# A change to a kernel

A Trainium2 kernel in raw Bass. Each change is traced through the code before it is run; then its result is given, and at the end why.

## The kernel

This version passes the check below.

~~~python
from contextlib import ExitStack
import concourse.bass as bass
from concourse import mybir
F32 = mybir.dt.float32
I32 = mybir.dt.int32
ALU = mybir.AluOpType
ACT = mybir.ActivationFunctionType
P = 128
DMA = 16
TILES_PER_TURN = 2
GROUP = 4
QUADS = 4
def dlrm_tower(nc, x_t, ids, tables, w1, b1, w2, b2, w3, y_out):
    B, F = ids.shape
    D = x_t.shape[0]
    NF = F + 1
    H1, H2 = w1.shape[1], w2.shape[1]
    N1, N2 = H1 // P, H2 // P
    TILES = B // P
    TURNS = TILES // TILES_PER_TURN
    HALF = 2 * P
    GROUPS = [list(range(f, min(f + GROUP, F))) for f in range(0, F, GROUP)]
    NG = len(GROUPS)
    BANK_SAMPLES = P // 2
    ROUNDS = BANK_SAMPLES // QUADS
    assert D == P and TILES % TILES_PER_TURN == 0 and NG % 2 == 1
    assert ROUNDS * F * 4 <= 2048
    pair_row = [sum(F - r for r in range(i)) for i in range(F)]
    PAIRS = F * NF // 2
    k_rows = [min(P, PAIRS - k) for k in range(0, PAIRS, P)]
    KZ = len(k_rows)
    z_moves = []
    for i in range(F):
        at, j, end = pair_row[i], i, F
        while j < end:
            n = min(end - j, P - at % P)
            z_moves.append((i, j, n, at // P, at % P))
            at, j = at + n, j + n
    with ExitStack() as ctx:
        def sb(name, shape, dt=F32):
            return ctx.enter_context(nc.sbuf_tensor(name, shape, dt))
        def psum(name, shape):
            return ctx.enter_context(nc.psum_tensor(name, shape, F32))
        def sem(name):
            return ctx.enter_context(nc.semaphore(name))
        identity = sb("identity", [P, P])
        x_sb = sb("x_sb", [P, B])
        idx_all = sb("idx_all", [P, TILES, F], I32)
        idx = sb("idx", [P, TILES_PER_TURN, F], I32)
        rows = sb("rows", [P, TILES_PER_TURN, F, D])
        emb = sb("emb", [P, TILES_PER_TURN, P, NF])
        dots = sb("dots", [F, F, HALF])
        z = sb("z", [P, KZ, HALF])
        w1_sb = sb("w1_sb", [P, KZ + 1, H1])
        w2_sb = sb("w2_sb", [P, N1, H2])
        w3_sb = sb("w3_sb", [P, N2])
        b1_sb = sb("b1_sb", [P, N1])
        b2_sb = sb("b2_sb", [P, N2])
        h1 = sb("h1", [P, N1, HALF])
        h2 = sb("h2", [P, N2, HALF])
        y_sb = sb("y_sb", [1, B])
        turned = [psum(f"turned{i}", [P, 512]) for i in range(2)]
        dot_ps = [psum(f"dot_ps{i}", [P, 512]) for i in range(2)]
        h1_ps = psum("h1_ps", [P, N1, HALF])
        h2_ps = psum("h2_ps", [P, N2, HALF])
        y_ps = psum("y_ps", [P, 512])
        weights_in = sem("weights_in")
        x_in = sem("x_in")
        identity_zero = sem("identity_zero")
        identity_ready = sem("identity_ready")
        idx_in = sem("idx_in")
        idx_ready = sem("idx_ready")
        rows_in = [[sem(f"rows_in{u}_{g}") for g in range(NG)] for u in range(TILES_PER_TURN)]
        pool_steps = sem("pool_steps")
        sp_steps = sem("sp_steps")
        turned_full = sem("turned_full")
        emb_act = sem("emb_act")
        emb_dve = sem("emb_dve")
        emb_x = sem("emb_x")
        dots_full = [sem(f"dots_full{k}") for k in range(2)]
        dots_act = sem("dots_act")
        dots_dve = sem("dots_dve")
        z_in = sem("z_in")
        h1_full = sem("h1_full")
        h1_ready = sem("h1_ready")
        h2_full = sem("h2_full")
        h2_ready = sem("h2_ready")
        y_full = sem("y_full")
        y_ready = sem("y_ready")
        y_stored = sem("y_stored")
        def count(value):
            return not isinstance(value, int) or value > 0
        def tiles_before(turn, u):
            return turn * TILES_PER_TURN + u
        def groups_before(turn, u, g):
            return turn * (TILES_PER_TURN * NG) + (u * NG + g)
        def even_groups_before(turn, u, g):
            return turn * (TILES_PER_TURN * NG // 2) + (u * NG + g + 1) // 2
        def odd_groups_before(turn, u, g):
            return turn * (TILES_PER_TURN * NG // 2) + (u * NG + g) // 2
        def is_even(u, g):
            return (u * NG + g) % 2 == 0
        block = ctx.enter_context(nc.Block())
        @block.sync
        def _(sp):
            def move_pairs(half):
                sp.wait_ge(dots_act, half * 2 + 2)
                sp.wait_ge(dots_dve, half * 2 + 2)
                sp.sem_inc(sp_steps, 1)
                if count(half):
                    sp.wait_ge(h1_full, half * N1)
                for i, j, n, chunk, row in z_moves:
                    sp.dma_start(z[row:row + n, chunk, :], dots[i:i + 1, j:j + n, :]).then_inc(z_in, DMA)
            sp.dma_start(idx_all[:, :, :], ids.rearrange("(t p) f -> p t f", p=P)).then_inc(idx_in, DMA)
            sp.dma_start(x_sb[:, :], x_t).then_inc(x_in, DMA)
            for c, k in enumerate(k_rows):
                sp.dma_start(w1_sb[0:k, c, :], w1[c * P:c * P + k, :]).then_inc(weights_in, DMA)
            sp.dma_start(w1_sb[:, KZ, :], w1[PAIRS:PAIRS + D, :]).then_inc(weights_in, DMA)
            sp.dma_start(w2_sb[:, :, :], w2.rearrange("(c p) n -> p c n", p=P)).then_inc(weights_in, DMA)
            sp.dma_start(w3_sb[:, :], w3).then_inc(weights_in, DMA)
            sp.dma_start(b1_sb[:, :], b1).then_inc(weights_in, DMA)
            sp.dma_start(b2_sb[:, :], b2).then_inc(weights_in, DMA)
            move_pairs(0)
            with sp.Fori(1, TURNS) as turn:
                move_pairs(turn)
            sp.wait_ge(y_ready, B // HALF)
            sp.dma_start(y_out, y_sb[:, :]).then_inc(y_stored, DMA)
            sp.wait_ge(y_stored, DMA)
        WEIGHTS = DMA * (KZ + 1 + 4)
        @block.gpsimd
        def _(pool):
            pool.memset(identity[:, :], 0.0).then_inc(identity_zero, 1)
            pool.wait_ge(identity_zero, 1)
            pool.affine_select(out=identity[:, :], in_=identity[:, :], compare_op=ALU.not_equal, fill=1.0,
                               base=0, pattern=[[-1, P]], channel_multiplier=1).then_inc(identity_ready, 1)
            def gather(turn, u):
                if count(turn):
                    pool.wait_ge(turned_full, groups_before(turn - 1, u, NG))
                    pool.sem_inc(pool_steps, 1)
                pool.tensor_copy(idx[:, u, :], idx_all[:, tiles_before(turn, u), :]).then_inc(idx_ready, 1)
                for g, group in enumerate(GROUPS):
                    if g == 0:
                        pool.wait_ge(idx_ready, tiles_before(turn, u) + 1)
                    if count(turn):
                        pool.wait_ge(turned_full, groups_before(turn - 1, u, g) + 1)
                    pool.sem_inc(pool_steps, 1)
                    for f in group:
                        pool.indirect_dma_start(
                            out=rows[:, u, f, :], out_offset=None, in_=tables[f],
                            in_offset=bass.IndirectOffsetOnAxis(ap=idx[:, u, f:f + 1], axis=0),
                        ).then_inc(rows_in[u][g], DMA)
            pool.wait_ge(idx_in, DMA)
            for u in range(TILES_PER_TURN):
                gather(0, u)
            with pool.Fori(1, TURNS) as turn:
                for u in range(TILES_PER_TURN):
                    gather(turn, u)
        @block.tensor
        def _(pe):
            def transpose_tile(turn, u):
                for g, group in enumerate(GROUPS):
                    pe.wait_ge(rows_in[u][g], turn * (DMA * len(group)) + DMA * len(group))
                    if is_even(u, g):
                        bank, taken, before = turned[0], emb_act, even_groups_before(turn, u, g)
                    else:
                        bank, taken, before = turned[1], emb_dve, odd_groups_before(turn, u, g)
                    if count(before):
                        pe.wait_ge(taken, before)
                    for n, f in enumerate(group):
                        last = pe.transpose(bank[:, n * P:(n + 1) * P], rows[:, u, f, :], identity[:, :])
                    last.then_inc(turned_full, 1)
            def dot_tile(turn, u):
                pe.wait_ge(emb_act, even_groups_before(turn, u, NG))
                pe.wait_ge(emb_dve, odd_groups_before(turn, u, NG))
                pe.wait_ge(emb_x, tiles_before(turn, u) + 1)
                for k, taken in enumerate((dots_act, dots_dve)):
                    before = tiles_before(turn, u)
                    if count(before):
                        pe.wait_ge(taken, before)
                    for r in range(ROUNDS):
                        for a in range(QUADS):
                            s = k * BANK_SAMPLES + r * QUADS + a
                            last = pe.matmul(dot_ps[k][32 * a:32 * a + F, r * F:(r + 1) * F],
                                             emb[:, u, s, 0:F], emb[:, u, s, 1:NF], start=True, stop=True)
                    last.then_inc(dots_full[k], 1)
            def mlp(half):
                pe.wait_ge(z_in, half * (DMA * len(z_moves)) + DMA * len(z_moves))
                for n in range(N1):
                    for c, k in enumerate(k_rows):
                        pe.matmul(h1_ps[:, n, :], w1_sb[0:k, c, n * P:(n + 1) * P], z[0:k, c, :],
                                  start=c == 0, stop=False)
                    pe.matmul(h1_ps[:, n, :], w1_sb[:, KZ, n * P:(n + 1) * P],
                              x_sb[:, bass.ds(half * HALF, HALF)], start=False, stop=True).then_inc(h1_full, 1)
                for n in range(N2):
                    for c in range(N1):
                        if n == 0:
                            pe.wait_ge(h1_ready, half * N1 + c + 1)
                        last = pe.matmul(h2_ps[:, n, :], w2_sb[:, c, n * P:(n + 1) * P], h1[:, c, :],
                                         start=c == 0, stop=c == N1 - 1)
                    last.then_inc(h2_full, 1)
                for c in range(N2):
                    pe.wait_ge(h2_ready, half * N2 + c + 1)
                    last = pe.matmul(y_ps[0:1, 0:HALF], w3_sb[:, c:c + 1], h2[:, c, :],
                                     start=c == 0, stop=c == N2 - 1)
                last.then_inc(y_full, 1)
            pe.wait_ge(identity_ready, 1)
            for u in range(TILES_PER_TURN):
                transpose_tile(0, u)
                dot_tile(0, u)
            pe.wait_ge(weights_in, WEIGHTS)
            pe.wait_ge(x_in, DMA)
            with pe.Fori(1, TURNS) as turn:
                transpose_tile(turn, 0)
                dot_tile(turn, 0)
                mlp(turn - 1)
                transpose_tile(turn, 1)
                dot_tile(turn, 1)
            mlp(TURNS - 1)
        def copy_group(eng, copy, turn, u, g, done):
            eng.wait_ge(turned_full, groups_before(turn, u, g) + 1)
            if g < 2:
                if count(turn):
                    eng.wait_ge(dots_full[1], tiles_before(turn - 1, u) + 1)
            group = GROUPS[g]
            source = turned[0 if is_even(u, g) else 1][:, 0:len(group) * P].rearrange("d (f s) -> d f s", s=P)
            target = emb[:, u, :, group[0]:group[-1] + 1].rearrange("d s f -> d f s")
            copy(target, source).then_inc(done, 1)
        def copy_dots(eng, copy, turn, u, k, done):
            tile = tiles_before(turn, u)
            eng.wait_ge(dots_full[k], tile + 1)
            if u % 2 == 0 and count(turn):
                eng.wait_ge(z_in, turn * (DMA * len(z_moves)))
            first = (u % 2) * P + k * BANK_SAMPLES
            for a in range(QUADS):
                source = dot_ps[k][32 * a:32 * a + F, 0:ROUNDS * F].rearrange("i (r j) -> i j r", j=F)
                target = dots[:, :, first + a:first + BANK_SAMPLES:QUADS]
                last = copy(target, source)
            last.then_inc(done, 1)
        @block.scalar
        def _(act):
            def copy(target, source):
                return act.activation(target, source, ACT.Copy)
            def tile(turn, u):
                for g in range(NG):
                    if is_even(u, g):
                        copy_group(act, copy, turn, u, g, emb_act)
                copy_dots(act, copy, turn, u, 0, dots_act)
            def mlp(half):
                for n in range(N1):
                    act.wait_ge(h1_full, half * N1 + n // 2 * 2 + 2)
                    act.activation(h1[:, n, :], h1_ps[:, n, :], ACT.Relu,
                                   bias=b1_sb[:, n:n + 1]).then_inc(h1_ready, 1)
                for n in range(N2):
                    act.wait_ge(h2_full, half * N2 + n // 2 * 2 + 2)
                    act.activation(h2[:, n, :], h2_ps[:, n, :], ACT.Relu,
                                   bias=b2_sb[:, n:n + 1]).then_inc(h2_ready, 1)
                act.wait_ge(y_full, half + 1)
                act.activation(y_sb[:, bass.ds(half * HALF, HALF)], y_ps[0:1, 0:HALF], ACT.Copy).then_inc(y_ready, 1)
            for u in range(TILES_PER_TURN):
                tile(0, u)
            act.wait_ge(weights_in, WEIGHTS)
            with act.Fori(1, TURNS) as turn:
                tile(turn, 0)
                mlp(turn - 1)
                tile(turn, 1)
            mlp(TURNS - 1)
        @block.vector
        def _(dve):
            def copy(target, source):
                return dve.tensor_copy(target, source)
            def tile(turn, u):
                if count(turn):
                    dve.wait_ge(dots_full[1], tiles_before(turn - 1, u) + 1)
                copy(emb[:, u, :, F], x_sb[:, bass.ds(tiles_before(turn, u) * P, P)]).then_inc(emb_x, 1)
                for g in range(NG):
                    if not is_even(u, g):
                        copy_group(dve, copy, turn, u, g, emb_dve)
                copy_dots(dve, copy, turn, u, 1, dots_dve)
            dve.wait_ge(x_in, DMA)
            for u in range(TILES_PER_TURN):
                tile(0, u)
            with dve.Fori(1, TURNS) as turn:
                for u in range(TILES_PER_TURN):
                    tile(turn, u)
def kernel(**inputs):
    import numpy as np
    import concourse.bacc as bacc
    from concourse.bass_utils import run_bass_kernel_spmd
    n_tables = np.asarray(inputs["ids"]).shape[1]
    names = [f"tbl_{f}" for f in range(n_tables)]
    arrays = {name: np.ascontiguousarray(inputs[name]) for name in names + ["ids", "W_top1", "W_top2"]}
    arrays["x_t"] = np.ascontiguousarray(np.asarray(inputs["r_dense_x"]).T)
    arrays["b1"] = np.ascontiguousarray(np.asarray(inputs["b_top1"]).reshape(-1, P).T)
    arrays["b2"] = np.ascontiguousarray(np.asarray(inputs["b_top2"]).reshape(-1, P).T)
    arrays["w3"] = np.ascontiguousarray(np.asarray(inputs["W_top3"]).reshape(-1, P).T)
    arrays = {f"in_{name}": a for name, a in arrays.items()}
    nc = bacc.Bacc("TRN2", target_bir_lowering=False, num_devices=1)
    d = {name: nc.dram_tensor(name, a.shape, mybir.dt.from_np(a.dtype), kind="ExternalInput").ap()
         for name, a in arrays.items()}
    n_samples = arrays["in_ids"].shape[0]
    y = nc.dram_tensor("y", (1, n_samples), F32, kind="ExternalOutput").ap()
    dlrm_tower(nc, d["in_x_t"], d["in_ids"], [d[f"in_{name}"] for name in names], d["in_W_top1"], d["in_b1"],
               d["in_W_top2"], d["in_b2"], d["in_w3"], y)
    r = run_bass_kernel_spmd(nc, [arrays], core_ids=[0])
    return np.asarray(r.results[0]["y"]).reshape(n_samples, 1)
~~~

## The check

Each version is built for the chip and then run in the instruction-level simulator with its race detector on. The run must end, and the outputs must be finite and agree with the reference within bounds. A version can fail by a data race, a semaphore race, a deadlock, NaN or inf, wrong values, a read of memory that it has not written, or a refusal by the build. The simulator fills memory that was never written with NaN and refuses most reads of bytes that still belong to an earlier tile.

## Change 1, to the kernel above

~~~diff
--- before.py
+++ after.py
@@ -2,29 +2,44 @@
 import concourse.bass as bass
 from concourse import mybir
 F32 = mybir.dt.float32
+F32R = mybir.dt.float32r
 I32 = mybir.dt.int32
 ALU = mybir.AluOpType
 ACT = mybir.ActivationFunctionType
 P = 128
 DMA = 16
-TILES_PER_TURN = 2
+LOOKED_UP = 7
+TILES_PER_TURN = 4
+ROW_SLOTS = 2
 GROUP = 4
 QUADS = 4
-def dlrm_tower(nc, x_t, ids, tables, w1, b1, w2, b2, w3, y_out):
-    B, F = ids.shape
+ONEHOT_SLOTS = 4
+def features_by_way(table_rows):
+    by_size = sorted(range(len(table_rows)), key=lambda f: (table_rows[f], f))
+    looked_up = sorted(by_size[:LOOKED_UP])
+    return [f for f in range(len(table_rows)) if f not in looked_up], looked_up
+def dlrm_tower(nc, x_t, ids, ids_looked, gathered, looked, w1, b1, w2, b2, w3, y_out):
+    B = ids.shape[0]
     D = x_t.shape[0]
+    NGATHER, NLOOK = len(gathered), len(looked)
+    F = NGATHER + NLOOK
     NF = F + 1
     H1, H2 = w1.shape[1], w2.shape[1]
     N1, N2 = H1 // P, H2 // P
     TILES = B // P
     TURNS = TILES // TILES_PER_TURN
+    TURN = TILES_PER_TURN * P
     HALF = 2 * P
-    GROUPS = [list(range(f, min(f + GROUP, F))) for f in range(0, F, GROUP)]
+    GROUPS = [list(range(f, min(f + GROUP, NGATHER))) for f in range(0, NGATHER, GROUP)]
     NG = len(GROUPS)
     BANK_SAMPLES = P // 2
     ROUNDS = BANK_SAMPLES // QUADS
-    assert D == P and TILES % TILES_PER_TURN == 0 and NG % 2 == 1
-    assert ROUNDS * F * 4 <= 2048
+    TABLE_P = 125
+    CHUNKS = looked[0][1].shape[0] // TABLE_P
+    ONEHOTS = NLOOK * CHUNKS
+    assert D == P and TILES_PER_TURN == 4 and TILES % TILES_PER_TURN == 0 and NG % 2 == 1
+    assert ROUNDS * F * 4 <= 2048 and CHUNKS % ONEHOT_SLOTS == 0
+    assert all(table.shape[0] == TABLE_P * CHUNKS for _, table in looked)
     pair_row = [sum(F - r for r in range(i)) for i in range(F)]
     PAIRS = F * NF // 2
     k_rows = [min(P, PAIRS - k) for k in range(0, PAIRS, P)]
@@ -44,33 +59,52 @@
         def sem(name):
             return ctx.enter_context(nc.semaphore(name))
         identity = sb("identity", [P, P])
-        x_sb = sb("x_sb", [P, B])
+        x_sb = sb("x_sb", [P, 2, HALF])
         idx_all = sb("idx_all", [P, TILES, F], I32)
-        idx = sb("idx", [P, TILES_PER_TURN, F], I32)
-        rows = sb("rows", [P, TILES_PER_TURN, F, D])
+        idx = sb("idx", [P, ROW_SLOTS, F], I32)
+        rows = sb("rows", [P, ROW_SLOTS, NGATHER, D])
         emb = sb("emb", [P, TILES_PER_TURN, P, NF])
-        dots = sb("dots", [F, F, HALF])
+        dots = sb("dots", [P, F * HALF])
+        h1 = sb("h1", [P, N1 * HALF])
+        dots_ijs = dots[0:F, :].rearrange("i (j s) -> i j s", s=HALF)
+        h1_nb = h1[:, :].rearrange("p (n b) -> p n b", b=HALF)
         z = sb("z", [P, KZ, HALF])
         w1_sb = sb("w1_sb", [P, KZ + 1, H1])
         w2_sb = sb("w2_sb", [P, N1, H2])
         w3_sb = sb("w3_sb", [P, N2])
         b1_sb = sb("b1_sb", [P, N1])
         b2_sb = sb("b2_sb", [P, N2])
-        h1 = sb("h1", [P, N1, HALF])
         h2 = sb("h2", [P, N2, HALF])
-        y_sb = sb("y_sb", [1, B])
+        y_sb = sb("y_sb", [1, 2, HALF])
+        table_hi = sb("table_hi", [TABLE_P, NLOOK, CHUNKS * D], F32R)
+        table_lo = sb("table_lo", [TABLE_P, NLOOK, CHUNKS * D], F32R)
+        ids_sb = sb("ids_sb", [P, NLOOK, TURN], I32)
+        row_of = sb("row_of", [P, CHUNKS])
+        onehot = sb("onehot", [TABLE_P, ONEHOT_SLOTS, TURN], F32R)
+        fit = F * HALF // (CHUNKS * D)
+        raw = [(dots, k) if k < fit else (h1, k - fit) for k in range(NLOOK)]
+        raw = [where[0:TABLE_P, k * CHUNKS * D:(k + 1) * CHUNKS * D] for where, k in raw]
         turned = [psum(f"turned{i}", [P, 512]) for i in range(2)]
         dot_ps = [psum(f"dot_ps{i}", [P, 512]) for i in range(2)]
+        looked_ps = psum("looked_ps", [P, TURN])
         h1_ps = psum("h1_ps", [P, N1, HALF])
         h2_ps = psum("h2_ps", [P, N2, HALF])
-        y_ps = psum("y_ps", [P, 512])
+        y_ps = h1_ps[0:1, 0, :]
         weights_in = sem("weights_in")
-        x_in = sem("x_in")
+        x_in = [sem("x_in_even"), sem("x_in_odd")]
         identity_zero = sem("identity_zero")
         identity_ready = sem("identity_ready")
+        row_of_ready = sem("row_of_ready")
         idx_in = sem("idx_in")
         idx_ready = sem("idx_ready")
-        rows_in = [[sem(f"rows_in{u}_{g}") for g in range(NG)] for u in range(TILES_PER_TURN)]
+        rows_in = [[sem(f"rows_in{v}_{g}") for g in range(NG)] for v in range(ROW_SLOTS)]
+        table_in = [sem(f"table_in{k}") for k in range(NLOOK)]
+        hi_ready = sem("hi_ready")
+        lo_ready = sem("lo_ready")
+        ids_in = sem("ids_in")
+        onehot_ready = sem("onehot_ready")
+        onehot_used = sem("onehot_used")
+        looked_taken = sem("looked_taken")
         pool_steps = sem("pool_steps")
         sp_steps = sem("sp_steps")
         turned_full = sem("turned_full")
@@ -92,6 +126,8 @@
             return not isinstance(value, int) or value > 0
         def tiles_before(turn, u):
             return turn * TILES_PER_TURN + u
+        def halves_before(turn, u):
+            return turn * (TILES_PER_TURN // 2) + u // 2
         def groups_before(turn, u, g):
             return turn * (TILES_PER_TURN * NG) + (u * NG + g)
         def even_groups_before(turn, u, g):
@@ -103,6 +139,17 @@
         block = ctx.enter_context(nc.Block())
         @block.sync
         def _(sp):
+            def load_ids(turn):
+                if count(turn):
+                    sp.wait_ge(onehot_ready, turn * ONEHOTS)
+                    sp.sem_inc(sp_steps, 1)
+                sp.dma_start(ids_sb[:, :, :], ids_looked[:, bass.ds(turn * TURN, TURN)].partition_broadcast(P)) \
+                    .then_inc(ids_in, DMA)
+            def load_x(half, parity, wait=True):
+                if wait:
+                    sp.wait_ge(h1_full, (half - 1) * N1)
+                    sp.sem_inc(sp_steps, 1)
+                sp.dma_start(x_sb[:, parity, :], x_t[:, bass.ds(half * HALF, HALF)]).then_inc(x_in[parity], DMA)
             def move_pairs(half):
                 sp.wait_ge(dots_act, half * 2 + 2)
                 sp.wait_ge(dots_dve, half * 2 + 2)
@@ -110,9 +157,15 @@
                 if count(half):
                     sp.wait_ge(h1_full, half * N1)
                 for i, j, n, chunk, row in z_moves:
-                    sp.dma_start(z[row:row + n, chunk, :], dots[i:i + 1, j:j + n, :]).then_inc(z_in, DMA)
+                    sp.dma_start(z[row:row + n, chunk, :], dots_ijs[i:i + 1, j:j + n, :]).then_inc(z_in, DMA)
+            def store_y(half, parity):
+                sp.wait_ge(y_ready, half + 1)
+                sp.sem_inc(sp_steps, 1)
+                sp.dma_start(y_out[:, bass.ds(half * HALF, HALF)], y_sb[:, parity, :]).then_inc(y_stored, DMA)
             sp.dma_start(idx_all[:, :, :], ids.rearrange("(t p) f -> p t f", p=P)).then_inc(idx_in, DMA)
-            sp.dma_start(x_sb[:, :], x_t).then_inc(x_in, DMA)
+            load_ids(0)
+            load_x(0, 0, wait=False)
+            load_x(1, 1, wait=False)
             for c, k in enumerate(k_rows):
                 sp.dma_start(w1_sb[0:k, c, :], w1[c * P:c * P + k, :]).then_inc(weights_in, DMA)
             sp.dma_start(w1_sb[:, KZ, :], w1[PAIRS:PAIRS + D, :]).then_inc(weights_in, DMA)
@@ -122,10 +175,17 @@
             sp.dma_start(b2_sb[:, :], b2).then_inc(weights_in, DMA)
             move_pairs(0)
             with sp.Fori(1, TURNS) as turn:
-                move_pairs(turn)
-            sp.wait_ge(y_ready, B // HALF)
-            sp.dma_start(y_out, y_sb[:, :]).then_inc(y_stored, DMA)
-            sp.wait_ge(y_stored, DMA)
+                load_ids(turn)
+                load_x(turn * 2, 0)
+                store_y(turn * 2 - 2, 0)
+                move_pairs(turn * 2 - 1)
+                load_x(turn * 2 + 1, 1)
+                store_y(turn * 2 - 1, 1)
+                move_pairs(turn * 2)
+            store_y(TURNS * 2 - 2, 0)
+            move_pairs(TURNS * 2 - 1)
+            store_y(TURNS * 2 - 1, 1)
+            sp.wait_ge(y_stored, DMA * TURNS * 2)
         WEIGHTS = DMA * (KZ + 1 + 4)
         @block.gpsimd
         def _(pool):
@@ -133,22 +193,23 @@
             pool.wait_ge(identity_zero, 1)
             pool.affine_select(out=identity[:, :], in_=identity[:, :], compare_op=ALU.not_equal, fill=1.0,
                                base=0, pattern=[[-1, P]], channel_multiplier=1).then_inc(identity_ready, 1)
+            pool.iota(row_of[:, :], pattern=[[1, CHUNKS]], base=0, channel_multiplier=CHUNKS,
+                      allow_small_or_imprecise_dtypes=True).then_inc(row_of_ready, 1)
             def gather(turn, u):
-                if count(turn):
-                    pool.wait_ge(turned_full, groups_before(turn - 1, u, NG))
+                v = u % ROW_SLOTS
+                if count(groups_before(turn, u - ROW_SLOTS, NG)):
+                    pool.wait_ge(turned_full, groups_before(turn, u - ROW_SLOTS, NG))
                     pool.sem_inc(pool_steps, 1)
-                pool.tensor_copy(idx[:, u, :], idx_all[:, tiles_before(turn, u), :]).then_inc(idx_ready, 1)
+                pool.tensor_copy(idx[:, v, :], idx_all[:, tiles_before(turn, u), :]).then_inc(idx_ready, 1)
+                pool.wait_ge(idx_ready, tiles_before(turn, u) + 1)
+                pool.sem_inc(pool_steps, 1)
                 for g, group in enumerate(GROUPS):
-                    if g == 0:
-                        pool.wait_ge(idx_ready, tiles_before(turn, u) + 1)
-                    if count(turn):
-                        pool.wait_ge(turned_full, groups_before(turn - 1, u, g) + 1)
-                    pool.sem_inc(pool_steps, 1)
-                    for f in group:
+                    for n in group:
+                        feature, table = gathered[n]
                         pool.indirect_dma_start(
-                            out=rows[:, u, f, :], out_offset=None, in_=tables[f],
-                            in_offset=bass.IndirectOffsetOnAxis(ap=idx[:, u, f:f + 1], axis=0),
-                        ).then_inc(rows_in[u][g], DMA)
+                            out=rows[:, v, n, :], out_offset=None, in_=table,
+                            in_offset=bass.IndirectOffsetOnAxis(ap=idx[:, v, feature:feature + 1], axis=0),
+                        ).then_inc(rows_in[v][g], DMA)
             pool.wait_ge(idx_in, DMA)
             for u in range(TILES_PER_TURN):
                 gather(0, u)
@@ -157,9 +218,25 @@
                     gather(turn, u)
         @block.tensor
         def _(pe):
+            def look_up(turn):
+                for k in range(NLOOK):
+                    if count(turn * NLOOK + k):
+                        pe.wait_ge(looked_taken, turn * NLOOK + k)
+                    if isinstance(turn, int):
+                        pe.wait_ge(hi_ready, k + 1)
+                        pe.wait_ge(lo_ready, k + 1)
+                    for c in range(CHUNKS):
+                        slot = onehot[:, c % ONEHOT_SLOTS, :]
+                        pe.wait_ge(onehot_ready, turn * ONEHOTS + (k * CHUNKS + c + 1))
+                        pe.matmul(looked_ps[:, :], table_hi[:, k, c * D:(c + 1) * D], slot,
+                                  start=c == 0, stop=False)
+                        last = pe.matmul(looked_ps[:, :], table_lo[:, k, c * D:(c + 1) * D], slot,
+                                         start=False, stop=c == CHUNKS - 1)
+                        last.then_inc(onehot_used, 1)
             def transpose_tile(turn, u):
+                v = u % ROW_SLOTS
                 for g, group in enumerate(GROUPS):
-                    pe.wait_ge(rows_in[u][g], turn * (DMA * len(group)) + DMA * len(group))
+                    pe.wait_ge(rows_in[v][g], halves_before(turn, u) * (DMA * len(group)) + DMA * len(group))
                     if is_even(u, g):
                         bank, taken, before = turned[0], emb_act, even_groups_before(turn, u, g)
                     else:
@@ -167,9 +244,11 @@
                     if count(before):
                         pe.wait_ge(taken, before)
                     for n, f in enumerate(group):
-                        last = pe.transpose(bank[:, n * P:(n + 1) * P], rows[:, u, f, :], identity[:, :])
+                        last = pe.transpose(bank[:, n * P:(n + 1) * P], rows[:, v, f, :], identity[:, :])
                     last.then_inc(turned_full, 1)
             def dot_tile(turn, u):
+                if u == 0:
+                    pe.wait_ge(looked_taken, turn * NLOOK + NLOOK)
                 pe.wait_ge(emb_act, even_groups_before(turn, u, NG))
                 pe.wait_ge(emb_dve, odd_groups_before(turn, u, NG))
                 pe.wait_ge(emb_x, tiles_before(turn, u) + 1)
@@ -183,39 +262,44 @@
                             last = pe.matmul(dot_ps[k][32 * a:32 * a + F, r * F:(r + 1) * F],
                                              emb[:, u, s, 0:F], emb[:, u, s, 1:NF], start=True, stop=True)
                     last.then_inc(dots_full[k], 1)
-            def mlp(half):
+            def mlp(half, parity):
                 pe.wait_ge(z_in, half * (DMA * len(z_moves)) + DMA * len(z_moves))
                 for n in range(N1):
                     for c, k in enumerate(k_rows):
                         pe.matmul(h1_ps[:, n, :], w1_sb[0:k, c, n * P:(n + 1) * P], z[0:k, c, :],
                                   start=c == 0, stop=False)
-                    pe.matmul(h1_ps[:, n, :], w1_sb[:, KZ, n * P:(n + 1) * P],
-                              x_sb[:, bass.ds(half * HALF, HALF)], start=False, stop=True).then_inc(h1_full, 1)
+                    pe.matmul(h1_ps[:, n, :], w1_sb[:, KZ, n * P:(n + 1) * P], x_sb[:, parity, :],
+                              start=False, stop=True).then_inc(h1_full, 1)
                 for n in range(N2):
                     for c in range(N1):
                         if n == 0:
                             pe.wait_ge(h1_ready, half * N1 + c + 1)
-                        last = pe.matmul(h2_ps[:, n, :], w2_sb[:, c, n * P:(n + 1) * P], h1[:, c, :],
+                        last = pe.matmul(h2_ps[:, n, :], w2_sb[:, c, n * P:(n + 1) * P], h1_nb[:, c, :],
                                          start=c == 0, stop=c == N1 - 1)
                     last.then_inc(h2_full, 1)
                 for c in range(N2):
                     pe.wait_ge(h2_ready, half * N2 + c + 1)
-                    last = pe.matmul(y_ps[0:1, 0:HALF], w3_sb[:, c:c + 1], h2[:, c, :],
-                                     start=c == 0, stop=c == N2 - 1)
+                    last = pe.matmul(y_ps, w3_sb[:, c:c + 1], h2[:, c, :], start=c == 0, stop=c == N2 - 1)
                 last.then_inc(y_full, 1)
             pe.wait_ge(identity_ready, 1)
+            look_up(0)
             for u in range(TILES_PER_TURN):
                 transpose_tile(0, u)
                 dot_tile(0, u)
-            pe.wait_ge(weights_in, WEIGHTS)
-            pe.wait_ge(x_in, DMA)
+                if u == 0:
+                    pe.wait_ge(weights_in, WEIGHTS)
+                if u == 2:
+                    mlp(0, 0)
             with pe.Fori(1, TURNS) as turn:
-                transpose_tile(turn, 0)
-                dot_tile(turn, 0)
-                mlp(turn - 1)
-                transpose_tile(turn, 1)
-                dot_tile(turn, 1)
-            mlp(TURNS - 1)
+                look_up(turn)
+                for u in range(TILES_PER_TURN):
+                    transpose_tile(turn, u)
+                    dot_tile(turn, u)
+                    if u == 0:
+                        mlp(turn * 2 - 1, 1)
+                    if u == 2:
+                        mlp(turn * 2, 0)
+            mlp(TURNS * 2 - 1, 1)
         def copy_group(eng, copy, turn, u, g, done):
             eng.wait_ge(turned_full, groups_before(turn, u, g) + 1)
             if g < 2:
@@ -226,69 +310,114 @@
             target = emb[:, u, :, group[0]:group[-1] + 1].rearrange("d s f -> d f s")
             copy(target, source).then_inc(done, 1)
         def copy_dots(eng, copy, turn, u, k, done):
-            tile = tiles_before(turn, u)
-            eng.wait_ge(dots_full[k], tile + 1)
-            if u % 2 == 0 and count(turn):
-                eng.wait_ge(z_in, turn * (DMA * len(z_moves)))
+            eng.wait_ge(dots_full[k], tiles_before(turn, u) + 1)
+            half = halves_before(turn, u)
+            if u % 2 == 0 and count(half):
+                eng.wait_ge(z_in, half * (DMA * len(z_moves)))
             first = (u % 2) * P + k * BANK_SAMPLES
             for a in range(QUADS):
                 source = dot_ps[k][32 * a:32 * a + F, 0:ROUNDS * F].rearrange("i (r j) -> i j r", j=F)
-                target = dots[:, :, first + a:first + BANK_SAMPLES:QUADS]
+                target = dots_ijs[:, :, first + a:first + BANK_SAMPLES:QUADS]
                 last = copy(target, source)
             last.then_inc(done, 1)
         @block.scalar
         def _(act):
             def copy(target, source):
                 return act.activation(target, source, ACT.Copy)
+            def take_looked_up(turn):
+                for k in range(NLOOK):
+                    act.wait_ge(onehot_used, turn * ONEHOTS + (k + 1) * CHUNKS)
+                    if k == 0 and count(turn):
+                        act.wait_ge(dots_full[1], tiles_before(turn, 0))
+                    source = looked_ps[:, :].rearrange("d (u s) -> d u s", s=P)
+                    copy(emb[:, :, :, NGATHER + k], source).then_inc(looked_taken, 1)
             def tile(turn, u):
                 for g in range(NG):
                     if is_even(u, g):
                         copy_group(act, copy, turn, u, g, emb_act)
                 copy_dots(act, copy, turn, u, 0, dots_act)
-            def mlp(half):
+            def mlp(half, parity):
                 for n in range(N1):
-                    act.wait_ge(h1_full, half * N1 + n // 2 * 2 + 2)
-                    act.activation(h1[:, n, :], h1_ps[:, n, :], ACT.Relu,
+                    act.wait_ge(h1_full, half * N1 + (n // 2 * 2 + 2))
+                    act.activation(h1_nb[:, n, :], h1_ps[:, n, :], ACT.Relu,
                                    bias=b1_sb[:, n:n + 1]).then_inc(h1_ready, 1)
                 for n in range(N2):
-                    act.wait_ge(h2_full, half * N2 + n // 2 * 2 + 2)
+                    act.wait_ge(h2_full, half * N2 + (n // 2 * 2 + 2))
                     act.activation(h2[:, n, :], h2_ps[:, n, :], ACT.Relu,
                                    bias=b2_sb[:, n:n + 1]).then_inc(h2_ready, 1)
                 act.wait_ge(y_full, half + 1)
-                act.activation(y_sb[:, bass.ds(half * HALF, HALF)], y_ps[0:1, 0:HALF], ACT.Copy).then_inc(y_ready, 1)
+                if not isinstance(half, int) or half > 1:
+                    act.wait_ge(y_stored, (half - 1) * DMA)
+                act.activation(y_sb[:, parity, :], y_ps, ACT.Copy).then_inc(y_ready, 1)
+            for k, (_, table) in enumerate(looked):
+                act.dma_start(raw[k], table.rearrange("(p c) d -> p (c d)", c=CHUNKS)).then_inc(table_in[k], DMA)
+            for k in range(NLOOK):
+                act.wait_ge(table_in[k], DMA)
+                copy(table_hi[:, k, :], raw[k]).then_inc(hi_ready, 1)
+            take_looked_up(0)
             for u in range(TILES_PER_TURN):
                 tile(0, u)
-            act.wait_ge(weights_in, WEIGHTS)
+                if u == 0:
+                    act.wait_ge(weights_in, WEIGHTS)
+                if u == 2:
+                    mlp(0, 0)
             with act.Fori(1, TURNS) as turn:
-                tile(turn, 0)
-                mlp(turn - 1)
-                tile(turn, 1)
-            mlp(TURNS - 1)
+                take_looked_up(turn)
+                for u in range(TILES_PER_TURN):
+                    tile(turn, u)
+                    if u == 0:
+                        mlp(turn * 2 - 1, 1)
+                    if u == 2:
+                        mlp(turn * 2, 0)
+            mlp(TURNS * 2 - 1, 1)
         @block.vector
         def _(dve):
             def copy(target, source):
                 return dve.tensor_copy(target, source)
+            def make_onehots(turn):
+                dve.wait_ge(ids_in, turn * DMA + DMA)
+                for n in range(ONEHOTS):
+                    k, c = divmod(n, CHUNKS)
+                    if isinstance(turn, int) and c == 0:
+                        dve.wait_ge(hi_ready, k + 1)
+                        dve.tensor_tensor(table_lo[:, k, :], raw[k], table_hi[:, k, :].bitcast(F32),
+                                          ALU.subtract).then_inc(lo_ready, 1)
+                    if count(turn * ONEHOTS + (n + 1 - ONEHOT_SLOTS)):
+                        dve.wait_ge(onehot_used, turn * ONEHOTS + (n + 1 - ONEHOT_SLOTS))
+                    dve.tensor_scalar(onehot[:, c % ONEHOT_SLOTS, :], ids_sb[0:TABLE_P, k, :],
+                                      row_of[0:TABLE_P, c:c + 1], None, ALU.is_equal).then_inc(onehot_ready, 1)
             def tile(turn, u):
+                dve.wait_ge(x_in[u // 2], turn * DMA + DMA)
                 if count(turn):
                     dve.wait_ge(dots_full[1], tiles_before(turn - 1, u) + 1)
-                copy(emb[:, u, :, F], x_sb[:, bass.ds(tiles_before(turn, u) * P, P)]).then_inc(emb_x, 1)
+                copy(emb[:, u, :, F], x_sb[:, u // 2, (u % 2) * P:(u % 2 + 1) * P]).then_inc(emb_x, 1)
                 for g in range(NG):
                     if not is_even(u, g):
                         copy_group(dve, copy, turn, u, g, emb_dve)
                 copy_dots(dve, copy, turn, u, 1, dots_dve)
-            dve.wait_ge(x_in, DMA)
+            dve.wait_ge(row_of_ready, 1)
+            make_onehots(0)
             for u in range(TILES_PER_TURN):
                 tile(0, u)
             with dve.Fori(1, TURNS) as turn:
+                make_onehots(turn)
                 for u in range(TILES_PER_TURN):
                     tile(turn, u)
 def kernel(**inputs):
     import numpy as np
     import concourse.bacc as bacc
     from concourse.bass_utils import run_bass_kernel_spmd
-    n_tables = np.asarray(inputs["ids"]).shape[1]
+    ids = np.asarray(inputs["ids"])
+    n_samples, n_tables = ids.shape
     names = [f"tbl_{f}" for f in range(n_tables)]
-    arrays = {name: np.ascontiguousarray(inputs[name]) for name in names + ["ids", "W_top1", "W_top2"]}
+    arrays = {name: np.ascontiguousarray(inputs[name]) for name in names + ["ids", "W_top2"]}
+    gathered, looked_up = features_by_way([arrays[name].shape[0] for name in names])
+    order = gathered + looked_up + [n_tables]
+    row = {pair: n for n, pair in enumerate(zip(*np.triu_indices(n_tables + 1, k=1)))}
+    pairs = [row[min(a, b), max(a, b)] for i, a in enumerate(order) for b in order[i + 1:]]
+    w1 = np.asarray(inputs["W_top1"])
+    arrays["w1"] = np.ascontiguousarray(w1[np.array(pairs + list(range(len(pairs), w1.shape[0])))])
+    arrays["ids_looked"] = np.ascontiguousarray(ids.T[np.array(looked_up)])
     arrays["x_t"] = np.ascontiguousarray(np.asarray(inputs["r_dense_x"]).T)
     arrays["b1"] = np.ascontiguousarray(np.asarray(inputs["b_top1"]).reshape(-1, P).T)
     arrays["b2"] = np.ascontiguousarray(np.asarray(inputs["b_top2"]).reshape(-1, P).T)
@@ -297,9 +426,9 @@
     nc = bacc.Bacc("TRN2", target_bir_lowering=False, num_devices=1)
     d = {name: nc.dram_tensor(name, a.shape, mybir.dt.from_np(a.dtype), kind="ExternalInput").ap()
          for name, a in arrays.items()}
-    n_samples = arrays["in_ids"].shape[0]
     y = nc.dram_tensor("y", (1, n_samples), F32, kind="ExternalOutput").ap()
-    dlrm_tower(nc, d["in_x_t"], d["in_ids"], [d[f"in_{name}"] for name in names], d["in_W_top1"], d["in_b1"],
-               d["in_W_top2"], d["in_b2"], d["in_w3"], y)
+    dlrm_tower(nc, d["in_x_t"], d["in_ids"], d["in_ids_looked"], [(f, d[f"in_tbl_{f}"]) for f in gathered],
+               [(f, d[f"in_tbl_{f}"]) for f in looked_up], d["in_w1"], d["in_b1"], d["in_W_top2"], d["in_b2"],
+               d["in_w3"], y)
     r = run_bass_kernel_spmd(nc, [arrays], core_ids=[0])
     return np.asarray(r.results[0]["y"]).reshape(n_samples, 1)
~~~

### Trace

**Step 1. The hunks in order.**
- Constants: `TILES_PER_TURN` 2→4, `ROW_SLOTS = 2`, `LOOKED_UP = 7`, `ONEHOT_SLOTS = 4`, `F32R`.
- Shapes: `GROUPS` covers only `NGATHER` features; `CHUNKS`, `ONEHOTS` and asserts are new.
- SBUF: `x_sb` and `y_sb` become two half slots. `rows` and `idx` have two slots. `dots` widens and `h1` is declared flat, so that `raw` lies in them. New: `table_hi`, `table_lo`, `ids_sb`, `row_of`, `onehot`.
- PSUM: `looked_ps` is new, and `y_ps` becomes `h1_ps[0:1, 0, :]`.
- Semaphores: `x_in` splits by parity; `table_in`, `hi_ready`, `lo_ready`, `ids_in`, `onehot_ready`, `onehot_used`, `looked_taken` and `row_of_ready` are new.
- SP: `load_ids`, `load_x` and `store_y` run inside the loop.
- Pool: iota and a two-slot gather.
- PE: `look_up`, and `mlp` after u=0 and u=2.
- ACT: table loads, high parts, `take_looked_up`, and a `y_stored` wait.
- DVE: low parts, one-hots, x from half slots.
- Host: features and W1 rows are reordered.

**Step 2. Shapes.** The inputs' sizes are not printed. Take F=26 as an illustration: NGATHER=19 and NG=5, odd. `TILES_PER_TURN * NG // 2` is 10, and `even_groups_before(turn, 3, 5)` is turn·10+10, consistent. With 1000-row tables CHUNKS=8 and ONEHOTS=56. A raw table is 1024 floats, `fit` = 6656//1024 = 6, and the seventh lands in `h1`, which needs N1=4. With N1=4 and N2=2 the banks are 2+2+1+2+1 = 8. The SBUF total depends on B through `idx_all`, so no exact total can be formed.

**Step 3. Does the two-slot gather overwrite live rows?** Turn 0: u=0 gives −5 and u=1 gives 0, so neither waits. u=2 waits `turned_full` ≥ 5, all of tile 0. At turn 1, u=0 the value is 20−5 = 15, tiles 0 to 2, and slot 0's last user was tile 2. PE's wait is `halves_before` = turn·2+u//2 earlier uses of that slot, plus one. Each `rows_in[v][g]` is refilled only after PE took its full count. This closes on `pool.wait_ge(turned_full, groups_before(turn, u - ROW_SLOTS, NG))`.

**Step 4. Are the raw tables read before `dots` and `h1` replace them?** ACT loads each table with its own `table_in[k]`, then writes `table_hi`. DVE waits `hi_ready` and subtracts. The first `copy_dots` waits `dots_full[0]` ≥ 1; PE gives that after `look_up(0)`, which waited `lo_ready` through NLOOK. `h1` is written later still. The aliasing holds.

**Step 5. The one-hot ring.** n=0..3 gives n+1−4 ≤ 0, with no wait. n=4 rewrites slot 0 after `onehot_used` ≥ 1. n=55 waits 52. At turn 1, n=0 waits 56−3 = 53, meaning n=52, the last user of slot 0, is consumed. PE waits `onehot_ready` n+1. `looked_ps` is rewritten only after `looked_taken` = turn·7+k. ACT's next-turn write into `emb` waits `dots_full[1]` ≥ 4·turn, and dot tile 0 waits turn·7+7. All counts agree.

**Step 6. New operands.** The one-hot compares int ids with an fp32 `[P,1]` scalar; the vector engine converts integers, exactly below 2^24. The float32r operands have writers: an ACT copy, a subtract and the compare. Matmul width 512 fits one bank, and K=125 is within the array. GpSimd's iota touches SBUF only. Nothing printed shows an illegal operand.

**Step 7. Is `y_ps` inside `h1_ps` safe?** The y matmul follows the full wait on `h1_ready`, so ACT has read h1_ps. The next `mlp` overwrites it after intervening dot tiles, whose `emb_act` waits cover ACT copies issued after the y activation: mlp(0) is followed by tile 3 on both engines. ScalarE is strict FIFO and those increments come on completion, so the bank is free.

**Step 8. x slots.** `load_x(2t, 0)` waits `h1_full` ≥ (2t−1)·N1, so mlp(2t−2) has read slot 0. DVE's reads of that half precede its dots, hence z, hence that mlp. Each parity has its own semaphore, with one load in flight. Counts turn·16+16 match.

**Step 9. Can SP's order block?** At t=1: load_ids waits 56; load_x(2) waits mlp(0), whose pairs were moved before the loop; store_y(0) waits `y_ready` 1; move_pairs(1) waits 4 dots. PE can then run tile 4 and mlp(1). Next, load_x(3), store_y(1) and move_pairs(2) all need only mlp(1) and tiles 4 and 5. No cycle appears.

**Step 10. Does the `y_stored` wait identify the store it needs?** ACT has `act.wait_ge(y_stored, (half - 1) * DMA)` before overwriting `y_sb[:, parity, :]`. For half=2 the value is 16, meaning store 0. SP issues store 0 after `y_ready` ≥ 1 and store 1 after `y_ready` ≥ 2, both with `.then_inc(y_stored, DMA)`. Between them SP runs `move_pairs(1)` and `load_x(3)`, and neither waits `y_stored`.

ACT sets `y_ready` to 2 in mlp(1), where its own wait is (1−1)·16 = 0. So store 1 may be issued with no wait for store 0's count, and before ACT reaches the wait in mlp(2). The Trainium skill's DMA page says a DMA's engines post their increments independently and that two DMAs in flight sharing one semaphore can fill a count between them. It also says completion is not FIFO per issuing engine. Thus 16 can come from part of store 0 plus part of store 1.

**Step 11. Does another edge order them?** Only `sp.wait_ge(y_stored, DMA * TURNS * 2)` at the end waits on SP. For half=3, ACT waits 32 with no other wait on the counts of stores 1 and 2, the same shape. Tile work between mlp(1) and mlp(2) adds no wait on `y_stored`: no `z_in`, `x_in` or `h1_full` wait counts store 0's increments. `y_sb` slot 0 could then be rewritten under store 0's read.

**Step 12. The other shared DMA counts.** `z_in` is waited as a whole half, and the next half's moves follow `h1_full`. `weights_in` is waited at its total. `ids_in` has one load in flight, since the next follows `onehot_ready`. Only `y_stored` is ambiguous.

**Step 13. Forecast.** The arithmetic, slots and aliasing hold. The fault is ACT's partial wait on `y_stored`, first met in turn 1 at half 2; the increments of two unordered stores can satisfy it. A semaphore race should be reported, ahead of the `y_sb` overwrite that would follow. The remaining doubts are the unprinted sizes and whether the detector orders stores of one queue.

Verdict before the run: it fails with a semaphore race (chance of passing: 17 in 100).

### Result

The version failed with a semaphore race.

~~~text
SemaphoreRace: Activation (I-3102) waits for semaphore $148 y_stored >= 16, which can be met by SP (I-130) (incremented it to 16) and also by SP (I-184) (incremented it to 32): on hardware the wait may pass after either.
~~~

## Trying a fix

Steps 10 and 11 found this: the message's Activation wait `y_stored >= 16` is the half=2 wait, and SP's increments to 16 and to 32 fit stores 0 and 1. A repair can count each `y_sb` slot's stores apart, including half 3 onward and the final wait.

~~~diff
--- before.py
+++ after.py
@@ -122,5 +122,5 @@
         y_full = sem("y_full")
         y_ready = sem("y_ready")
-        y_stored = sem("y_stored")
+        y_stored = [sem("y_stored_even"), sem("y_stored_odd")]
         def count(value):
             return not isinstance(value, int) or value > 0
@@ -162,5 +162,5 @@
                 sp.wait_ge(y_ready, half + 1)
                 sp.sem_inc(sp_steps, 1)
-                sp.dma_start(y_out[:, bass.ds(half * HALF, HALF)], y_sb[:, parity, :]).then_inc(y_stored, DMA)
+                sp.dma_start(y_out[:, bass.ds(half * HALF, HALF)], y_sb[:, parity, :]).then_inc(y_stored[parity], DMA)
             sp.dma_start(idx_all[:, :, :], ids.rearrange("(t p) f -> p t f", p=P)).then_inc(idx_in, DMA)
             load_ids(0)
@@ -186,5 +186,6 @@
             move_pairs(TURNS * 2 - 1)
             store_y(TURNS * 2 - 1, 1)
-            sp.wait_ge(y_stored, DMA * TURNS * 2)
+            for stored in y_stored:
+                sp.wait_ge(stored, DMA * TURNS)
         WEIGHTS = DMA * (KZ + 1 + 4)
         @block.gpsimd
@@ -348,5 +349,5 @@
                 act.wait_ge(y_full, half + 1)
                 if not isinstance(half, int) or half > 1:
-                    act.wait_ge(y_stored, (half - 1) * DMA)
+                    act.wait_ge(y_stored[parity], (half - parity) * (DMA // 2))
                 act.activation(y_sb[:, parity, :], y_ps, ACT.Copy).then_inc(y_ready, 1)
             for k, (_, table) in enumerate(looked):
~~~

Halves 2 and 3 each wait 16 on their own parity, halves 4 and 5 wait 32. The next store of a parity follows `y_ready`, which follows ACT's wait for that slot's previous store, so no other increment can fill the count. SP ends on `DMA * TURNS` for each of two semaphores. One semaphore is added. The remaining risk is a numerical or ordering fault hidden behind the first; recounted slots and waits show none. Chance of passing: 86 in 100.

The patched version passed the check.

The pass confirms that separate parity counts close the reported race, and that no further fault shows in this check; the patched version was not run on a chip. The patch cures the fault: 16 on a slot's semaphore can come only from that slot's first store. Both `y_sb` slots stay, at the price of one more semaphore. The printed code shows no other place to mend.

## Why change 1 failed

The deciding rule is on the Trainium skill's DMA page: a wait below the full count is unsound when two DMAs in flight share one semaphore. Where a wait counts a DMA's increments, an increment that the wait did not count is safe only if it is ordered after the wait or after the increments that the wait counted; store 1's is ordered after neither.

The original kernel kept a full `y_sb` of `[1, B]`, stored once and never rewritten, so ACT had no wait on a store.

On the chip too the count in the wait does not by itself show that store 0 has ended. Whether ACT then overwrites data that is still being read depends on ring order. Within one ring a later packet's write comes after an earlier packet's read. `load_x(3)`, a load of 128 partitions that is spread over all 16 engines, is issued on SP after store 0, and ACT's rewrite at half 2 follows its completion through `x_in[1]`, `emb_x` and `h1_full`. That orders the reads of store 0 before the rewrite, by a side effect of another load and not by the wait. For the last half no `load_x` follows the store of its slot; only the moves into `z` and one further store do, and how the moves are spread depends on the unprinted F. Not run on a chip.

The trace in hindsight. Step 10 decided it: its "part of store 0 plus part of store 1" is the pair of increments that the result reports. Step 11 holds in that no `z_in`, `x_in` or `h1_full` wait counts store 0's increments. Its sentence that slot 0 could be rewritten under store 0's read goes too far for half 2, since it leaves out ring order: the completion of `load_x(3)` on all 16 rings comes after store 0's reads there.

Recounted: 15 for the gather at turn 1, 53 and 52 for the one-hot ring, 32 at half 3. Step 2's sizes were an illustration, since the inputs are not printed. The result settles the closing doubt whether the detector orders stores of one queue: it does not let that order close the wait. The patched version leaves alone the aliasing, the `y_ps` overlay and the one-hot ring that the trace cleared, and it passed.

To carry over. When a whole-output buffer becomes a small ring stored in pieces, check each wait that frees a slot: if a later store can add to the same DMA semaphore before that wait, and its increments are not ordered after those that the wait counts, the count does not identify the earlier store.
